# Line work rebalanced between ScalarE and VectorE, inverse line groups regrouped into uniform two-bank units, and the mirrored-row subtraction gathered on GpSimd

A Trainium2 kernel in raw Bass, reviewed for correctness before it was run.

## The reference

~~~python
import numpy as np
import jax
import jax.numpy as jnp
def _softmax(x, axis=-1):
    return jax.nn.softmax(x, axis=axis)
def _gelu(x):
    return jax.nn.gelu(x, approximate=True)
def _silu(x):
    return jax.nn.silu(x)
def _sigmoid(x):
    return jax.nn.sigmoid(x)
def _layernorm(x, axis=-1, eps=1e-5):
    m = jnp.mean(x, axis=axis, keepdims=True)
    v = jnp.var(x, axis=axis, keepdims=True)
    return (x - m) / jnp.sqrt(v + eps)
def _scatter_add(tgt, idx, src, axis=0):
    return tgt.at[idx].add(src)
def _segment_sum(src, seg, n):
    return jax.ops.segment_sum(src, seg, n)
kernel_name = 'mk_conv_seq_d1_conv_nhwc768_a81cee'
def setup_inputs(seed: int = 0):
    np.random.seed(seed)
    _w = jnp.asarray
    def _rec_inputs():
        import jax
        import jax.numpy as jnp
        _gk = jax.random.key(seed)
        x = -4.65e-05 + 0.9999 * jax.random.normal(jax.random.fold_in(_gk, 1), (4, 128, 128, 768), jnp.float32)
        return x
    x = _rec_inputs()
    def _L0_conv_setup():
        import jax, jax.numpy as jnp
        import numpy as np
        B, H, W, C = (4, 128, 128, 768)
        NUM_BLOCKS = 8
        BLOCK = C // NUM_BLOCKS
        HSF = 1
        SCALE = 0.02
        LAMBD = 0.01
        HARD_FRAC = 1.0
        def softshrink(v, lambd):
            return jnp.where(v > lambd, v - lambd, jnp.where(v < -lambd, v + lambd, 0.0))
        key = jax.random.key(seed)
        ks = jax.random.split(key, 5)
        return {'x': jax.random.normal(ks[0], (B, H, W, C), dtype=jnp.float32), 'w1': SCALE * jax.random.normal(ks[1], (2, NUM_BLOCKS, BLOCK, BLOCK * HSF), dtype=jnp.float32), 'b1': SCALE * jax.random.normal(ks[2], (2, NUM_BLOCKS, BLOCK * HSF), dtype=jnp.float32), 'w2': SCALE * jax.random.normal(ks[3], (2, NUM_BLOCKS, BLOCK * HSF, BLOCK), dtype=jnp.float32), 'b2': SCALE * jax.random.normal(ks[4], (2, NUM_BLOCKS, BLOCK), dtype=jnp.float32)}
    _L0_conv_all = _L0_conv_setup()
    _L0_conv_in = {k: v for k, v in _L0_conv_all.items() if k in ('w1', 'b1', 'w2', 'b2', )}
    del _L0_conv_all
    return {
        "x": x,
        "L0_conv_w1": _L0_conv_in["w1"],
        "L0_conv_b1": _L0_conv_in["b1"],
        "L0_conv_w2": _L0_conv_in["w2"],
        "L0_conv_b2": _L0_conv_in["b2"],
    }
def reference(x, L0_conv_w1, L0_conv_b1, L0_conv_w2, L0_conv_b2):
    import jax
    import jax.numpy as jnp
    def _L0_conv_ref(x, w1, b1, w2, b2):
        import jax, jax.numpy as jnp
        import numpy as np
        B, H, W, C = (4, 128, 128, 768)
        NUM_BLOCKS = 8
        BLOCK = C // NUM_BLOCKS
        HSF = 1
        SCALE = 0.02
        LAMBD = 0.01
        HARD_FRAC = 1.0
        def softshrink(v, lambd):
            return jnp.where(v > lambd, v - lambd, jnp.where(v < -lambd, v + lambd, 0.0))
        bias = x
        dtype = x.dtype
        xf = jnp.fft.rfft2(x.astype(jnp.float32), axes=(1, 2), norm='ortho')
        b, h, wf, c = xf.shape
        xf = xf.reshape(b, h, wf, NUM_BLOCKS, BLOCK)
        total_modes = H * W // 2 + 1
        kept = min(int(total_modes * HARD_FRAC), wf)
        xr = jnp.real(xf[:, :, :kept])
        xi = jnp.imag(xf[:, :, :kept])
        o1r = jax.nn.relu(jnp.einsum('bhwni,nio->bhwno', xr, w1[0]) - jnp.einsum('bhwni,nio->bhwno', xi, w1[1]) + b1[0])
        o1i = jax.nn.relu(jnp.einsum('bhwni,nio->bhwno', xi, w1[0]) + jnp.einsum('bhwni,nio->bhwno', xr, w1[1]) + b1[1])
        o2r = jnp.einsum('bhwno,noi->bhwni', o1r, w2[0]) - jnp.einsum('bhwno,noi->bhwni', o1i, w2[1]) + b2[0]
        o2i = jnp.einsum('bhwno,noi->bhwni', o1i, w2[0]) + jnp.einsum('bhwno,noi->bhwni', o1r, w2[1]) + b2[1]
        o2r = softshrink(o2r, LAMBD)
        o2i = softshrink(o2i, LAMBD)
        if kept < wf:
            pad = [(0, 0), (0, 0), (0, wf - kept), (0, 0), (0, 0)]
            o2r = jnp.pad(o2r, pad)
            o2i = jnp.pad(o2i, pad)
        xc = (o2r + 1j * o2i).reshape(b, h, wf, c)
        out = jnp.fft.irfft2(xc, s=(H, W), axes=(1, 2), norm='ortho').astype(dtype)
        return out + bias
    def _gn(v, G=32, eps=1e-5):
        B_, H_, W_, C_ = v.shape
        g = v.reshape(B_, H_, W_, G, C_ // G)
        m = jnp.mean(g, axis=(1, 2, 4), keepdims=True)
        s = jnp.var(g, axis=(1, 2, 4), keepdims=True)
        return ((g - m) / jnp.sqrt(s + eps)).reshape(v.shape)
    def _ln_c(v, eps=1e-6):
        m = jnp.mean(v, axis=-1, keepdims=True)
        s = jnp.var(v, axis=-1, keepdims=True)
        return (v - m) / jnp.sqrt(s + eps)
    def _ln_t(v, eps=1e-5):
        m = jnp.mean(v, axis=-1, keepdims=True)
        s = jnp.var(v, axis=-1, keepdims=True)
        return (v - m) / jnp.sqrt(s + eps)
    def _to_tokens(v):
        B_, H_, W_, C_ = v.shape
        return v.reshape(B_, H_ * W_, C_)
    def _from_tokens(t, like):
        return t.reshape(like.shape)
    x = _L0_conv_ref(x, L0_conv_w1, L0_conv_b1, L0_conv_w2, L0_conv_b2)
    return x
_drawn_inputs = setup_inputs
def setup_inputs(seed=0):
    import zlib
    import numpy as np
    out = dict(_drawn_inputs(seed))
    spreads = {}
    factors = {'L0_conv_b1': 8.0}
    for name, (base, spread) in spreads.items():
        noise = np.random.default_rng([zlib.crc32(name.encode()), seed]).standard_normal(out[name].shape)
        drawn = base * np.exp(spread * noise) if base else spread * noise
        out[name] = jnp.asarray(drawn.astype(out[name].dtype))
    for name, factor in factors.items():
        out[name] = (out[name] * factor).astype(out[name].dtype)
    return out
~~~

## The kernel before

This version passed the check below.

Parts that the change does not touch are left out, as marked.

~~~python
from contextlib import ExitStack
import concourse.bass as bass
from concourse import mybir
ACT = mybir.ActivationFunctionType
ALU = mybir.AluOpType
F32 = mybir.dt.float32
F32R = mybir.dt.float32r
B, H, W, C = 4, 128, 128, 768
NB = 8
CB = C // NB
LAMBD = 0.01
HC = H // 2 + 1
HS = H // 2 - 1
HALF = 64
KW = W // 2 + 1
PAIRS = 2
STEPS = B * NB // PAIRS
BIG = 128
SMALL = 2 * CB - BIG
CUT = BIG - CB
CG = 4
LINE_SIZES = [CG] * 22 + [3, 2, 2, 1]
LINE_GROUPS = [(sum(LINE_SIZES[:i]), n) for i, n in enumerate(LINE_SIZES)]
NG = len(LINE_GROUPS)
assert sum(LINE_SIZES) == CB and NG % 2 == 0
RING = 5
def packer_a(g):
    return "act" if g < RING + 2 or g % 3 == 2 else "dve"
def packer_h(g):
    if g < RING or g in (10, 16, 22):
        return "act"
    return "dve" if g % 2 else "pool"
def mover(g):
    return "dve" if g >= 4 and g % 2 else "act"
def upto(owner, g, who):
    return sum(owner(i) == who for i in range(g + 1))
PACKED_A = {who: upto(packer_a, NG - 1, who) for who in ("act", "dve")}
PACKED_H = {who: upto(packer_h, NG - 1, who) for who in ("act", "dve", "pool")}
MOVED = {who: upto(mover, NG - 1, who) for who in ("act", "dve")}
UNITS = [(g, g + 1) for g in range(0, 22, 2)] + [(g,) for g in range(22, NG)]
NUNITS = len(UNITS)
UNIT_OF = {g: i for i, unit in enumerate(UNITS) for g in unit}
GROUP_PAIRS = ([[(6, 7), (8, 9), (10, 11), (12, 13)], [(0, 64), (14, 15), (16, 17), (18, 19)]]
               + [[(k + i, k + i + 1) for i in range(0, 8, 2)] for k in range(20, 60, 8)]
               + [[(60, 61), (62, 63)], [(2, 3), (4, 5)], [(1, None)]])
NU = len(GROUP_PAIRS)
EDGES = 1
PARTS = [(u, h) for u in range(NU) for h in range(-(-len(GROUP_PAIRS[u]) // 2))]
NP = len(PARTS)
LATE = 12
FOLD_ROWS = 10
FOLDS = -(-HALF // FOLD_ROWS)
FOLD_IN = {1: (0, 1, 2), 2: (3,), 3: (4,), 4: (5,), 5: (6,)}
HG = 5
NF = HC // HG
PLAIN = 4
HEAD = HG * PLAIN
TAIL = H - HEAD
POOL_MINUS = (5, 7, 9, 11)
FIRST_LINES = 22
STORE_AFTER = (1, 3, 5, 7, 9, 11, 12)
LOAD_ROWS = 16
PIECES = HALF // LOAD_ROWS
STORES = 2 * len(STORE_AFTER)
COLS = {}
_at = 0
for _name, _n in (("fwd_w", W), ("fwd_w_odd", W), ("fwd_h", H), ("inv_h", H), ("inv_w_even", W), ("inv_w_odd", W),
                  ("merge_even", H), ("merge_odd", H)):
    COLS[_name] = (_at, _at + _n)
    _at += _n
TABLE = _at
FWD = 2 * W
MIX = {}
# ... lines 74 to 78 left out
MIXED = _at
# ... lines 80 to 145 left out
def build(nc, x, mix, table, out):
    with ExitStack() as ctx:
        def sb(name, shape, dt=F32):
            return ctx.enter_context(nc.sbuf_tensor(name, shape, dt))
        def sem(name):
            return ctx.enter_context(nc.semaphore(name))
# ... lines 152 to 188 left out
        ps = ctx.enter_context(nc.psum_tensor("ps", [128, 8, 512], F32))
# ... lines 190 to 243 left out
        line_pack_sems = {"act": line_packed_act, "dve": line_packed_dve}
        pack_sems = {"act": packed_act, "dve": packed_dve, "pool": packed_pool}
        line_sems = {"act": line_act, "dve": line_dve}
        def mat(name):
# ... lines 248 to 253 left out
        def w1_sources():
            a, b = MIX["w1_small_small"][0], MIX["w1_small_big"][0]
            return ((slice(a, a + 2 * BIG), slice(0, 2 * BIG)), (slice(b, b + BIG), slice(2 * BIG, 3 * BIG)))
        def mix_part(name):
            a, b = MIX[name]
            return wts[:, a:b]
        Z_BANK, BIG_BANK, SMALL_BANK, OUT_BANK = 0, 1, 3, 4
        E_BANK = OUT_BANK + 1
        ROW0_BANK = 4
        def line_bank(stage, g):
            return (g + ROW0_BANK + 1) % 8 if stage == 0 else g % 8
        def row_bank(g):
            return 2 * ((g + 1) % 4)
        def lines_before(q, stage, g):
            return 2 * NG * q + stage * NG + g
        def moved_count(q, g, who):
            return MOVED[who] * q + upto(mover, g, who)
        def wait_moved(engine, q, g):
            who = mover(g)
            engine.wait_ge(line_sems[who], moved_count(q, g, who))
        def batch_of(g):
            return next(i for i, last in enumerate(STORE_AFTER) if g <= last)
        def batch_part(g):
            return 2 if g == NF - 1 else 1
        def wait_batch(engine, q, g):
            engine.wait_ge(batch_ready[batch_of(g)], 2 * q + 4)
        def wait_unit(engine, q, g):
            engine.wait_ge(head_moved, NUNITS * q + UNIT_OF[g] + 1)
            engine.wait_ge(lo_moved, NUNITS * q + UNIT_OF[g] + 1)
        def line_moves(g):
            c, n = LINE_GROUPS[g]
            return (ydg[0:127, :, c:c + n],
                    ps[0:127, line_bank(0, g), 0:n * 128].rearrange("p (c k) -> p k c", c=n))
        def unit_parts(i):
            unit = UNITS[i]
            c, n = LINE_GROUPS[unit[0]]
            bank, n = line_bank(1, unit[0]), n * len(unit)
            d = ps[:, bank:bank + len(unit), 0:n * 128 // len(unit)].rearrange("p b (c k) -> p k (b c)", k=128)
            return slice(c, c + n), d[:, 0:HEAD], d[:, HEAD:H]
        def ucopy_of(g):
            a, b = odd_rows(g)
            return ydg[:, a:b, :] if g < PLAIN else ucopy[:, a - HEAD:b - HEAD, :]
        def fold_rows(i):
            return max(FOLD_ROWS * i, 1), min(FOLD_ROWS * i + FOLD_ROWS, HALF)
        def line_pack_moves(p, g):
            c, n = LINE_GROUPS[g]
            return ring[g % RING][:, 0:n, 0:127], xs[p][:, 1:128, c:c + n].rearrange("p h c -> p c h")
        def pack_moves(g, a=0, b=128):
            c, n = LINE_GROUPS[g]
            return ring[g % RING][:, 0:n, a:b], ydg[:, a:b, c:c + n].rearrange("p k c -> p c k")
        def spectrum(kw):
            if kw in (0, KW - 1):
                return yedge, (0 if kw == 0 else 2)
            return ydg, 2 * kw
        def evens(u):
            return [a for a, _ in GROUP_PAIRS[u]]
        def odds(u):
            return [b for _, b in GROUP_PAIRS[u] if b is not None]
        def part_pairs(u, h):
            return GROUP_PAIRS[u][2 * h:2 * h + 2]
        def halves(u):
            return 2 if odds(u) else 1
        def part_at(u, h):
            return PARTS.index((u, h)) + 1
        def last_part(u):
            return part_at(u, (len(GROUP_PAIRS[u]) - 1) // 2)
        def z_bank(u, what):
            if u < 2 and what != 0:
                return OUT_BANK + 2 * u + (what == "small")
            return Z_BANK
        def out_set(u, h):
            return 1 if u == NU - 2 else h
        def out_banks(u, h):
            bank = OUT_BANK + 2 * out_set(u, h)
            return slice(bank, bank + 2)
        def set_before(u, h):
            return max([part_at(*o) for o in PARTS[:part_at(u, h) - 1] if out_set(*o) == out_set(u, h)], default=0)
        def small_rows(u):
            return BIG if odds(u) else SMALL
        def odd_rows(g):
            return max(HG * g, 1), min(HG * g + HG, H // 2)
        def mirror(t, a, b):
            return t[:, H - a:H - b:-1, :]
        with nc.Block() as block:
            @block.sync
            def _(sp):
                sp.dma_start(tab[:, 0:FWD], table[:, 0:FWD]).then_inc(fwd_loaded, 16)
                def load_x(n, b, p):
                    src = x[bass.ds(b, 1), :, :, bass.ds(n * CB, CB)].rearrange("o h w c -> (o w) h c")
                    for i in range(PIECES):
                        a, e = i * LOAD_ROWS, (i + 1) * LOAD_ROWS
                        for lo, hi in ((a, e + (e == HALF)), (H + 1 - e, H + 1 - max(a, 1))):
                            sp.dma_start(xs[p][:, lo:hi, :], src[:, lo:hi, :]).then_inc(x_loaded[p][i], 16)
                def load_weights(n):
                    sp.dma_start(wts[:], mix[bass.ds(n, 1)].rearrange("o p c -> (o p) c")).then_inc(weights_loaded, 16)
# ... lines 349 to 352 left out
                def step(t, last):
                    for p in range(PAIRS):
                        q = t * PAIRS + p
                        if p == PAIRS - 1 and not last:
                            sp.wait_ge(shrunk, NP * q + NP)
                            load_weights((q + 1) // B)
# ... lines 359 to 361 left out
                        for g in STORE_AFTER:
                            e = HG * (g + 1)
                            wait_batch(sp, q, g)
                            sp.dma_start(dst[:, a:e, :], xs[p][:, a:e, :]).then_inc(stored[p], 16)
                            lo, hi = H - min(e, H // 2) + 1, H - max(a, 1) + 1
                            sp.dma_start(dst[:, lo:hi, :], xs[p][:, lo:hi, :]).then_inc(stored[p], 16)
                            a = e
                        sp.wait_ge(stored[p], (t + 1) * 16 * STORES)
                        if not last:
                            load_x((q + PAIRS) // B, (q + PAIRS) % B, p)
                with sp.Fori(0, STEPS - 1) as t:
                    step(t, False)
                step(STEPS - 1, True)
            @block.tensor
            def _(pe):
                def forward_lines(q, p):
                    pe.wait_ge(uv_ready, NF * q + NF - 3)
                    pe.wait_ge(y_plus, NF * q + PLAIN)
                    pe.wait_ge(pairs_folded, FOLDS * (q + 1))
                    pe.matmul(ps[:, ROW0_BANK, 0:CB], mat("fwd_w"), xs[p][:, 0, :],
                              start=True, stop=True).then_inc(row0_done, 1)
                    for g in range(NG):
                        bank = line_bank(0, g)
                        if g == 7:
                            pe.wait_ge(row0_copied, q + 1)
                        elif g > 7:
                            wait_moved(pe, q, g - 8)
                        elif g % 2:
                            pe.wait_ge(uv_ready, NF * q + NF - 3 + (g + 1) // 2)
                        who = packer_a(g)
                        pe.wait_ge(line_pack_sems[who], PACKED_A[who] * q + upto(packer_a, g, who))
                        for j in range(LINE_GROUPS[g][1]):
                            o = ps[:, bank, j * 128:(j + 1) * 128]
                            slot = ring[g % RING][:, j, :]
                            pe.matmul(o[0:HALF], slot[:, 0:HALF], mat("fwd_w"), start=True, stop=True)
                            mm = pe.matmul(o[HALF:127], slot[:, HALF:127], mat("fwd_w_odd"), start=True, stop=True)
                        mm.then_inc(line_done, 1)
                def inverse_lines(q):
                    for g in range(NG):
                        if g >= 8:
                            wait_unit(pe, q, g - 8)
                        who = packer_h(g)
                        pe.wait_ge(pack_sems[who], PACKED_H[who] * q + upto(packer_h, g, who))
                        if g < RING:
                            pe.wait_ge(tail_packed, RING * q + g + 1)
                        for j in range(LINE_GROUPS[g][1]):
                            mm = pe.matmul(ps[:, line_bank(1, g), j * 128:(j + 1) * 128], ring[g % RING][:, j, :],
                                           mat("inv_h"), start=True, stop=True)
                        mm.then_inc(line_done, 1)
                def lines_moved(q):
                    for who in ("act", "dve"):
                        pe.wait_ge(line_sems[who], moved_count(q, NG - 1, who))
                def fwd_big(q, u, h):
                    if u == EDGES and h == 0:
                        pe.wait_ge(edges_copied, q + 1)
                    if h == 0 and u in (1, 2):
                        pe.wait_ge(zbig_ready, NP * q + part_at(u - 1, 0))
                    elif h == 0 and u > 2:
                        pe.wait_ge(zsmall_ready, NU * q + u)
                    elif u > 1:
# ... lines 422 to 510 left out
                def keep_warm(q, n):
                    pe.wait_ge(zsmall_ready, NU * q + NU)
                    for i in range(n):
                        pe.matmul(ps[:, Z_BANK, 0:H], mat("inv_h"), mat("fwd_h"), start=True, stop=True)
                def split_rows(o, hi, lo, a, b, cols):
                    yh, yl = yhi[:, a:b, cols], ylo[:, a - HEAD:b - HEAD, cols]
                    pe.matmul(o, lo, yh, start=True, stop=False)
                    pe.matmul(o, hi, yh, start=False, stop=False)
                    return pe.matmul(o, hi, yl, start=False, stop=True)
                def odd_part(q, g, cols):
                    a, b = odd_rows(g)
                    o = ps[:, row_bank(g) + 1, 0:(b - a) * CB].rearrange("p (h c) -> p h c", c=CB)[:, :, cols]
                    return split_rows(o, odd_hi[:], odd_lo[:], HC + a - 1, HC + b - 1, cols)
                def even_part(q, g, cols):
                    o = ps[:, row_bank(g), 0:HG * CB].rearrange("p (h c) -> p h c", c=CB)[:, :, cols]
                    a, b = HG * g, HG * g + HG
# ... lines 527 to 529 left out
                def rows(q, g):
                    if g >= 4:
                        pe.wait_ge(uv_ready, NF * q + NF + g - 3)
                    odd_part(q, g, slice(0, CB)).then_inc(v_done, 1)
                    even_part(q, g, slice(0, CB)).then_inc(u_done, 1)
                def first_rows(q):
                    c = LINE_GROUPS[FIRST_LINES][0]
                    wait_unit(pe, q, FIRST_LINES - 1)
                    pe.wait_ge(inv_lo_ready, 1)
                    odd_part(q, 0, slice(0, c))
                    even_part(q, 0, slice(0, c))
                    wait_unit(pe, q, NG - 1)
                    odd_part(q, 0, slice(c, CB)).then_inc(v_done, 1)
                    even_part(q, 0, slice(c, CB)).then_inc(u_done, 1)
                pe.wait_ge(fwd_loaded, 16)
                pe.wait_ge(cleared, 1)
                with pe.Fori(0, STEPS) as t:
                    for p in range(PAIRS):
# ... lines 548 to 581 left out
                        first_rows(q)
                        for g in range(1, NF):
                            rows(q, g)
            @block.scalar
            def _(act):
                def pack_lines(q, p, g):
                    if g >= RING:
                        act.wait_ge(line_done, lines_before(q, 0, g - RING) + 1)
                    act.copy(*line_pack_moves(p, g)).then_inc(line_packed_act, 1)
                def pack(q, g):
                    act.wait_ge(line_done, lines_before(q, 1, g - RING) + 1)
                    act.copy(*pack_moves(g)).then_inc(packed_act, 1)
                def lines(q, p):
                    for g in range(NG):
                        if mover(g) == "act":
                            act.wait_ge(line_done, lines_before(q, 0, g) + 1)
                            act.copy(*line_moves(g)).then_inc(line_act, 1)
                        n = g + RING
                        if n < NG and packer_a(n) == "act":
                            pack_lines(q, p, n)
                def inverse_lines(q):
                    for g in range(NG):
                        n = g + RING
                        if n < NG and packer_h(n) == "act":
                            pack(q, n)
                        if g == UNITS[UNIT_OF[g]][-1]:
                            cols, head, tail = unit_parts(UNIT_OF[g])
                            act.wait_ge(line_done, lines_before(q, 1, g) + 1)
                            act.copy(ydg[:, 0:HEAD, cols], head).then_inc(head_moved, 1)
                            act.copy(yhi[:, HEAD:H, cols], tail).then_inc(hi_moved, 1)
                def move_row0(q):
                    act.wait_ge(row0_done, q + 1)
                    act.copy(row0[:], ps[:, ROW0_BANK, 0:CB]).then_inc(row0_copied, 1)
                    act.wait_ge(row0_copied, q + 1)
                    act.dma_start(ydg[127:128, :, :], row0[:]).then_inc(row0_moved, 16)
                    act.dma_start(yedge[127:128, 0:4:2, :],
                                  row0[0:2]).then_inc(row0_moved, 16)
                def early_pack(q, g):
                    act.wait_ge(shrunk, NP * q + last_part(NU - 3))
                    act.copy(*pack_moves(g, LATE, 128)).then_inc(packed_act, 1)
                def copy_big(q, u, h):
                    act.wait_ge(zbig_done, NP * q + part_at(u, h))
                    if u == 0 and h == 0:
                        act.wait_ge(y_plus, NF * q + NF)
                        wait_batch(act, q - 1, POOL_MINUS[-1])
                    if u >= 2:
                        act.wait_ge(big_mixed, NU * q + u - 1)
                    k, n, m = len(part_pairs(u, h)) * H, len(evens(u)) * H, halves(u)
                    dst = zbig[u % 2][:, 0:m * n].rearrange("p (i n) -> p i n", i=m)[:, :, 2 * h * H:2 * h * H + k]
                    act.copy(dst, ps[:, z_bank(u, h), 0:m * k].rearrange("p (i n) -> p i n", i=m)).then_inc(zbig_ready, 1)
                def round_big(q, u):
                    act.wait_ge(zbig_ready, NP * q + last_part(u))
                    if u:
                        act.wait_ge(split_read, NU * q + u)
                    n = halves(u) * len(evens(u)) * H
                    act.copy(zhi[:, 0:n], zbig[u % 2][:, 0:n]).then_inc(zhi_ready, 1)
                def round_small(q, u):
                    act.wait_ge(zsmall_done, NU * q + u + 1)
                    if u >= 2:
                        act.wait_ge(big_mixed, NU * q + u - 1)
                    n, r = len(GROUP_PAIRS[u]) * H, small_rows(u)
                    act.copy(zsmall_hi[u % 2][0:r, 0:n],
                             ps[0:r, z_bank(u, "small"), 0:n]).then_inc(zsmall_hi_ready, 1)
                def relu(q, u):
                    n, r, m = len(evens(u)) * H, small_rows(u), halves(u)
                    b1 = mix_part("b1")
                    act.wait_ge(big_mixed, NU * q + u + 1)
                    if u:
                        act.wait_ge(hbig_read, NU * q + u)
                    act.activation(hbig[:, 0:m * n].rearrange("p (i n) -> p i n", i=m),
                                   ps[:, BIG_BANK:BIG_BANK + m, 0:n], ACT.Relu, bias=b1[:, 0:1]).then_inc(hbig_ready, 1)
                    act.wait_ge(small_mixed, NU * q + u + 1)
                    if u:
                        act.wait_ge(mix2_done, NP * q + last_part(u - 1))
                    act.activation(hsmall[0:r, 0:n], ps[0:r, SMALL_BANK, 0:n], ACT.Relu,
                                   bias=b1[0:r, 1:2]).then_inc(hsmall_ready, 1)
                def step(t, last):
                    for p in range(PAIRS):
# ... lines 660 to 687 left out
                        act.copy(ydg[:, 0:2, :].rearrange("p k c -> p (k c)"),
                                 ps[:, E_BANK, 0:2 * CB]).then_inc(merged, 1)
                        for g in range(2, RING):
                            early_pack(q, g)
# ... lines 692 to 694 left out
                        if not (last and p == PAIRS - 1):
                            act.wait_ge(pairs_folded, FOLDS * (q + 2))
                            act.wait_ge(line_done, lines_before(q + 1, 0, 0))
                            for g in range(RING):
                                pack_lines(q + 1, 1 - p, g)
                act.wait_ge(cleared, 1)
                act.wait_ge(pairs_folded, FOLDS)
                for g in range(RING):
                    pack_lines(0, 0, g)
                act.wait_ge(table_loaded, 16)
                act.copy(odd_hi[:], mat("inv_w_odd"))
                act.copy(even_hi[:], mat("inv_w_even")).then_inc(inv_hi_ready, 1)
                with act.Fori(0, STEPS - 1) as t:
                    step(t, False)
                step(STEPS - 1, True)
            @block.vector
            def _(dve):
                def fold(q, p, i):
                    a, b = fold_rows(i)
                    xp, xm = xs[p][:, a:b, :], mirror(xs[p], a, b)
                    if i == FOLDS - 1:
                        edges = xs[p][:, 0:HALF + 1:HALF, :]
                        dve.tensor_tensor(edges, edges, edges, ALU.add)
                    dve.tensor_tensor(xp, xp, xm, ALU.add).then_inc(pair_sums, 1)
                    dve.wait_ge(pair_sums, FOLDS * q + i + 1)
                    dve.scalar_tensor_tensor(xm, xm, -2.0, xp, ALU.mult, ALU.add).then_inc(pairs_folded, 1)
                def pack_lines(q, p, g):
                    dve.wait_ge(line_done, lines_before(q, 0, g - RING) + 1)
                    dve.tensor_copy(*line_pack_moves(p, g)).then_inc(line_packed_dve, 1)
                def pack(q, g):
                    dve.wait_ge(line_done, lines_before(q, 1, g - RING) + 1)
                    dve.tensor_copy(*pack_moves(g)).then_inc(packed_dve, 1)
                def lines(q, p):
                    for g in range(NG):
                        if mover(g) == "dve":
                            dve.wait_ge(line_done, lines_before(q, 0, g) + 1)
                            dve.tensor_copy(*line_moves(g)).then_inc(line_dve, 1)
                        n = g + RING
                        if n < NG and packer_a(n) == "dve":
                            pack_lines(q, p, n)
                def inverse_lines(q):
                    for g in range(NG):
                        n = g + RING
                        if n < NG and packer_h(n) == "dve":
                            pack(q, n)
                        if g == UNITS[UNIT_OF[g]][-1]:
                            cols, _, tail = unit_parts(UNIT_OF[g])
                            dve.wait_ge(hi_moved, NUNITS * q + UNIT_OF[g] + 1)
                            dve.tensor_tensor(ylo[:, :, cols], tail, yhi[:, HEAD:H, cols],
                                              ALU.subtract).then_inc(lo_moved, 1)
                def copy_edges(q):
                    for who in ("act", "dve"):
                        dve.wait_ge(line_sems[who], moved_count(q, NG - 1, who))
                    dve.tensor_copy(yedge[0:HALF, 0:4:2, :], ydg[0:HALF, 0:2, :])
                    dve.tensor_copy(yedge[HALF:127, 1:4:2, :], ydg[HALF:127, 0:2, :]).then_inc(edges_copied, 1)
                def split_weights(t):
                    dve.wait_ge(w1hi_ready, t + 1)
                    for w, to in w1_sources():
                        mm = dve.tensor_tensor(w1lo[:, w], wts[:, w], w1hi[:, to], ALU.subtract)
                    mm.then_inc(w1lo_ready, 1)
                def remainder(q, u):
                    dve.wait_ge(zhi_ready, NU * q + u + 1)
                    n = halves(u) * len(evens(u)) * H
                    dve.tensor_tensor(zlo[:, 0:n], zbig[u % 2][:, 0:n], zhi[:, 0:n], ALU.subtract).then_inc(zlo_ready, 1)
                    n, r = len(GROUP_PAIRS[u]) * H, small_rows(u)
                    dve.wait_ge(zsmall_hi_ready, NU * q + u + 1)
                    dve.tensor_tensor(zsmall_lo[u % 2][0:r, 0:n], ps[0:r, z_bank(u, "small"), 0:n],
                                      zsmall_hi[u % 2][0:r, 0:n], ALU.subtract).then_inc(zsmall_ready, 1)
                def shrink(q, u, h):
                    pairs, m = part_pairs(u, h), halves(u)
                    ne, at = len(pairs), part_at(u, h)
                    n = m * ne * 2 * CB
                    v, c = biased[at % 2][:, 0:n], clamped[:, 0:n]
                    def parts(t):
                        return t.rearrange("p (i k c) -> p i k c", i=m, c=2 * CB)
                    d = ps[:, out_banks(u, h), 0:ne * 2 * CB][:, 0:m].rearrange("p i (k c) -> p i k c", c=2 * CB)
                    b2 = mix_part("b2").rearrange("p (i k c) -> p i k c", i=1, k=1).broadcast_to([128, m, ne, 2 * CB])
                    dve.wait_ge(mix2_done, NP * q + at)
                    if at > 1:
                        dve.wait_ge(shrunk, NP * q + at - 1)
                    else:
                        dve.wait_ge(y_plus, NF * q + NF)
                    dve.tensor_tensor(parts(v), d, b2, ALU.add).then_inc(bias_done, 1)
                    dve.wait_ge(bias_done, NP * q + at)
                    dve.tensor_scalar(c, v, LAMBD, -LAMBD, ALU.min, ALU.max).then_inc(clamp_done, 1)
                    dve.wait_ge(clamp_done, NP * q + at)
                    first = 0
                    if (u, h) == (EDGES, 0):
                        dve.tensor_tensor(edge[:], parts(v)[:, :, 0, :], parts(c)[:, :, 0, :], ALU.subtract)
                        first = 1
                    lo = 2 * pairs[first][0]
                    dst = ydg[:, lo:lo + 2 * m * (ne - first), :].rearrange("p (k i r) c -> p i k (r c)", i=m, r=2)
                    dve.tensor_tensor(dst, parts(v)[:, :, first:ne, :], parts(c)[:, :, first:ne, :],
                                      ALU.subtract).then_inc(shrunk, 1)
                def add_halves(q, p, g):
                    a, b = odd_rows(g)
                    xm = mirror(xs[p], a, b)
                    u, v = (ps[:, row_bank(g) + i, 0:HG * CB].rearrange("p (h c) -> p h c", c=CB) for i in (0, 1))
                    dve.wait_ge(v_done, NF * q + g + 1)
                    dve.scalar_tensor_tensor(xm, xm, 0.5, v[:, 0:b - a, :], ALU.mult, ALU.add)
                    dve.wait_ge(u_done, NF * q + g + 1)
                    lo = a - HG * g
                    for h in (0, HALF):
                        if HG * g <= h < HG * g + HG:
                            dve.scalar_tensor_tensor(xs[p][:, h, :], xs[p][:, h, :], 0.5, u[:, h - HG * g, :],
                                                     ALU.mult, ALU.add)
                    dve.scalar_tensor_tensor(ucopy_of(g), xs[p][:, a:b, :], 0.5, u[:, lo:lo + b - a, :],
                                             ALU.mult, ALU.add).then_inc(uv_ready, 1)
                def subtract(q, p, g):
                    a, b = odd_rows(g)
                    xm = mirror(xs[p], a, b)
                    dve.wait_ge(y_plus, NF * q + NF + g + 1)
                    dve.tensor_tensor(xm, ucopy_of(g), xm, ALU.subtract).then_inc(batch_ready[batch_of(g)], batch_part(g))
                def wait_loaded(p, times, i):
                    a, b = fold_rows(i)
                    for piece in range(a // LOAD_ROWS, (b - 1) // LOAD_ROWS + 1):
                        dve.wait_ge(x_loaded[p][piece], times * 32)
                def fold_in(q, t, p, it):
                    for i in FOLD_IN[it]:
                        wait_loaded(1 - p, t + 1 + p, i)
                        fold(q + 1, 1 - p, i)
                def to_mixing(q, t, p):
                    lines(q, p)
                    copy_edges(q)
                    if p == 0:
# ... lines 820 to 822 left out
                def step(t, last):
                    for p in range(PAIRS):
                        q = t * PAIRS + p
                        fold_next = not (last and p == PAIRS - 1)
                        if fold_next:
                            fold_in(q, t, p, 1)
                        for it in range(2, NU + 2):
                            if it < NU:
                                remainder(q, it)
                            for h in range(2):
                                if (it - 2, h) in PARTS:
                                    shrink(q, it - 2, h)
                            if it in FOLD_IN and fold_next:
                                fold_in(q, t, p, it)
                        dve.wait_ge(merged, q + 1)
                        dve.wait_ge(shrunk, NP * q + NP)
                        for g in range(RING):
                            dve.tensor_copy(*pack_moves(g, 0, LATE)).then_inc(tail_packed, 1)
                        inverse_lines(q)
                        for g in range(NF + 2):
                            if g < NF:
                                add_halves(q, p, g)
                            if g >= 2 and g - 2 not in POOL_MINUS:
                                subtract(q, p, g - 2)
                        if fold_next:
                            to_mixing(q + 1, t + p, 1 - p)
                dve.memset(yedge[:], 0.0).then_inc(cleared, 1)
                dve.memset(clamped[0:1, 0:1], 0.0).then_inc(uv_ready, NF)
                dve.memset(clamped[0:1, 1:2], 0.0).then_inc(y_plus, NF)
                for i, ready in enumerate(batch_ready):
                    dve.memset(clamped[0:1, 2 + i:3 + i], 0.0).then_inc(ready, 2)
                dve.wait_ge(uv_ready, NF)
                dve.wait_ge(y_plus, NF)
                for ready in batch_ready:
                    dve.wait_ge(ready, 2)
                dve.wait_ge(cleared, 1)
# ... lines 859 to 862 left out
                dve.wait_ge(inv_hi_ready, 1)
                dve.tensor_tensor(odd_lo[:], mat("inv_w_odd"), odd_hi[:], ALU.subtract)
                dve.tensor_tensor(even_lo[:], mat("inv_w_even"), even_hi[:], ALU.subtract).then_inc(inv_lo_ready, 1)
                with dve.Fori(0, STEPS - 1) as t:
                    step(t, False)
                step(STEPS - 1, True)
            @block.gpsimd
            def _(pool):
                def pack(q, g):
                    pool.wait_ge(line_seen, PACKED_H["pool"] * q + upto(packer_h, g, "pool"))
                    pool.wait_ge(line_done, lines_before(q, 1, g - RING) + 1)
                    pool.tensor_tensor(turn[:], turn[:], turn[:], ALU.mult).then_inc(line_seen, 1)
                    pool.tensor_copy(*pack_moves(g)).then_inc(packed_pool, 1)
                def add(q, p, g):
                    a, b = odd_rows(g)
                    pool.wait_ge(uv_ready, NF * q + NF + g + 1)
                    pool.tensor_tensor(xs[p][:, a:b, :], ucopy_of(g), mirror(xs[p], a, b), ALU.add).then_inc(y_plus, 1)
                def subtract(q, p, g):
                    a, b = odd_rows(g)
                    xm = mirror(xs[p], a, b)
                    pool.wait_ge(y_plus, NF * q + NF + g + 1)
                    pool.tensor_tensor(xm, ucopy_of(g), xm, ALU.subtract).then_inc(batch_ready[batch_of(g)], 1)
                def step(t):
                    for p in range(PAIRS):
                        q = t * PAIRS + p
                        for g in range(RING, NG):
                            if packer_h(g) == "pool":
                                pack(q, g)
                        for g in range(NF):
                            add(q, p, g)
                            if g in POOL_MINUS:
                                subtract(q, p, g)
                pool.memset(turn[:], 0.0).then_inc(line_seen, 1)
                pool.wait_ge(line_seen, 1)
                with pool.Fori(0, STEPS) as t:
                    step(t)
def kernel(x, L0_conv_w1, L0_conv_b1, L0_conv_w2, L0_conv_b2):
    import numpy as np
    import concourse.bacc as bacc
    from concourse.bass_utils import run_bass_kernel_spmd
    nc = bacc.Bacc("TRN2", target_bir_lowering=False, num_devices=1)
    arrays = {"x": x, "mix": mixing_layout(L0_conv_w1, L0_conv_b1, L0_conv_w2, L0_conv_b2),
              "table": transform_table()}
    arrays = {name: np.ascontiguousarray(a) for name, a in arrays.items()}
    args = [nc.dram_tensor(f"in_{name}", a.shape, mybir.dt.from_np(a.dtype), kind="ExternalInput").ap()
            for name, a in arrays.items()]
    out = nc.dram_tensor("out", (B, H, W, C), F32, kind="ExternalOutput").ap()
# ... lines 910 to 913 left out
~~~

## The change

The change shifts load between engines around the FFT line stages. The last line groups become four groups of two lines, so that every inverse unit is a pair of PSUM banks moved by one copy per part, and the row stage can start on the first 80 columns. The packers and movers of the forward lines are redistributed between ScalarE and VectorE. All subtractions for the mirrored output rows move to GpSimd next to the additions, and the waits that protect `ydg` and `ucopy` now follow the batch semaphores.

~~~diff
--- before.py
+++ after.py
@@ -18,27 +18,31 @@
 BIG = 128
 SMALL = 2 * CB - BIG
 CUT = BIG - CB
 CG = 4
-LINE_SIZES = [CG] * 22 + [3, 2, 2, 1]
+LINE_SIZES = [CG] * 22 + [2] * 4
 LINE_GROUPS = [(sum(LINE_SIZES[:i]), n) for i, n in enumerate(LINE_SIZES)]
 NG = len(LINE_GROUPS)
 assert sum(LINE_SIZES) == CB and NG % 2 == 0
 RING = 5
 def packer_a(g):
-    return "act" if g < RING + 2 or g % 3 == 2 else "dve"
+    if g < 18:
+        return "act" if g < RING + 2 or g % 3 else "dve"
+    return "act" if g % 3 == 2 else "dve"
 def packer_h(g):
     if g < RING or g in (10, 16, 22):
         return "act"
     return "dve" if g % 2 else "pool"
 def mover(g):
-    return "dve" if g >= 4 and g % 2 else "act"
+    if g < 14:
+        return "act" if g < 4 or g % 3 == 2 else "dve"
+    return "dve" if g % 2 else "act"
 def upto(owner, g, who):
     return sum(owner(i) == who for i in range(g + 1))
 PACKED_A = {who: upto(packer_a, NG - 1, who) for who in ("act", "dve")}
 PACKED_H = {who: upto(packer_h, NG - 1, who) for who in ("act", "dve", "pool")}
 MOVED = {who: upto(mover, NG - 1, who) for who in ("act", "dve")}
-UNITS = [(g, g + 1) for g in range(0, 22, 2)] + [(g,) for g in range(22, NG)]
+UNITS = [(g, g + 1) for g in range(0, NG, 2)]
 NUNITS = len(UNITS)
 UNIT_OF = {g: i for i, unit in enumerate(UNITS) for g in unit}
 GROUP_PAIRS = ([[(6, 7), (8, 9), (10, 11), (12, 13)], [(0, 64), (14, 15), (16, 17), (18, 19)]]
                + [[(k + i, k + i + 1) for i in range(0, 8, 2)] for k in range(20, 60, 8)]
@@ -55,10 +59,9 @@
 NF = HC // HG
 PLAIN = 4
 HEAD = HG * PLAIN
 TAIL = H - HEAD
-POOL_MINUS = (5, 7, 9, 11)
-FIRST_LINES = 22
+FIRST_LINES = 20
 STORE_AFTER = (1, 3, 5, 7, 9, 11, 12)
 LOAD_ROWS = 16
 PIECES = HALF // LOAD_ROWS
 STORES = 2 * len(STORE_AFTER)
@@ -286,11 +289,18 @@
                     ps[0:127, line_bank(0, g), 0:n * 128].rearrange("p (c k) -> p k c", c=n))
         def unit_parts(i):
             unit = UNITS[i]
             c, n = LINE_GROUPS[unit[0]]
-            bank, n = line_bank(1, unit[0]), n * len(unit)
-            d = ps[:, bank:bank + len(unit), 0:n * 128 // len(unit)].rearrange("p b (c k) -> p k (b c)", k=128)
-            return slice(c, c + n), d[:, 0:HEAD], d[:, HEAD:H]
+            bank, m = line_bank(1, unit[0]), len(unit)
+            d = ps[:, bank:bank + m, 0:n * 128]
+            if n == CG:
+                d = d.rearrange("p b (c k) -> p k (b c)", k=128)
+            else:
+                d = d.rearrange("p b (c k) -> p k b c", k=128)
+            def taken(t):
+                t = t[:, :, c:c + m * n]
+                return t if n == CG else t.rearrange("p k (b c) -> p k b c", b=m)
+            return taken, d[:, 0:HEAD], d[:, HEAD:H]
         def ucopy_of(g):
             a, b = odd_rows(g)
             return ydg[:, a:b, :] if g < PLAIN else ucopy[:, a - HEAD:b - HEAD, :]
         def fold_rows(i):
@@ -375,9 +385,9 @@
             @block.tensor
             def _(pe):
                 def forward_lines(q, p):
                     pe.wait_ge(uv_ready, NF * q + NF - 3)
-                    pe.wait_ge(y_plus, NF * q + PLAIN)
+                    wait_batch(pe, q - 1, PLAIN - 1)
                     pe.wait_ge(pairs_folded, FOLDS * (q + 1))
                     pe.matmul(ps[:, ROW0_BANK, 0:CB], mat("fwd_w"), xs[p][:, 0, :],
                               start=True, stop=True).then_inc(row0_done, 1)
                     for g in range(NG):
@@ -604,12 +614,12 @@
                         n = g + RING
                         if n < NG and packer_h(n) == "act":
                             pack(q, n)
                         if g == UNITS[UNIT_OF[g]][-1]:
-                            cols, head, tail = unit_parts(UNIT_OF[g])
+                            taken, head, tail = unit_parts(UNIT_OF[g])
                             act.wait_ge(line_done, lines_before(q, 1, g) + 1)
-                            act.copy(ydg[:, 0:HEAD, cols], head).then_inc(head_moved, 1)
-                            act.copy(yhi[:, HEAD:H, cols], tail).then_inc(hi_moved, 1)
+                            act.copy(taken(ydg[:, 0:HEAD, :]), head).then_inc(head_moved, 1)
+                            act.copy(taken(yhi[:, HEAD:H, :]), tail).then_inc(hi_moved, 1)
                 def move_row0(q):
                     act.wait_ge(row0_done, q + 1)
                     act.copy(row0[:], ps[:, ROW0_BANK, 0:CB]).then_inc(row0_copied, 1)
                     act.wait_ge(row0_copied, q + 1)
@@ -622,9 +632,9 @@
                 def copy_big(q, u, h):
                     act.wait_ge(zbig_done, NP * q + part_at(u, h))
                     if u == 0 and h == 0:
                         act.wait_ge(y_plus, NF * q + NF)
-                        wait_batch(act, q - 1, POOL_MINUS[-1])
+                        wait_batch(act, q - 1, NF - 1)
                     if u >= 2:
                         act.wait_ge(big_mixed, NU * q + u - 1)
                     k, n, m = len(part_pairs(u, h)) * H, len(evens(u)) * H, halves(u)
                     dst = zbig[u % 2][:, 0:m * n].rearrange("p (i n) -> p i n", i=m)[:, :, 2 * h * H:2 * h * H + k]
@@ -737,11 +747,11 @@
                         n = g + RING
                         if n < NG and packer_h(n) == "dve":
                             pack(q, n)
                         if g == UNITS[UNIT_OF[g]][-1]:
-                            cols, _, tail = unit_parts(UNIT_OF[g])
+                            taken, _, tail = unit_parts(UNIT_OF[g])
                             dve.wait_ge(hi_moved, NUNITS * q + UNIT_OF[g] + 1)
-                            dve.tensor_tensor(ylo[:, :, cols], tail, yhi[:, HEAD:H, cols],
+                            dve.tensor_tensor(taken(ylo), tail, taken(yhi[:, HEAD:H, :]),
                                               ALU.subtract).then_inc(lo_moved, 1)
                 def copy_edges(q):
                     for who in ("act", "dve"):
                         dve.wait_ge(line_sems[who], moved_count(q, NG - 1, who))
@@ -772,9 +782,9 @@
                     dve.wait_ge(mix2_done, NP * q + at)
                     if at > 1:
                         dve.wait_ge(shrunk, NP * q + at - 1)
                     else:
-                        dve.wait_ge(y_plus, NF * q + NF)
+                        wait_batch(dve, q - 1, NF - 1)
                     dve.tensor_tensor(parts(v), d, b2, ALU.add).then_inc(bias_done, 1)
                     dve.wait_ge(bias_done, NP * q + at)
                     dve.tensor_scalar(c, v, LAMBD, -LAMBD, ALU.min, ALU.max).then_inc(clamp_done, 1)
                     dve.wait_ge(clamp_done, NP * q + at)
@@ -799,13 +809,8 @@
                             dve.scalar_tensor_tensor(xs[p][:, h, :], xs[p][:, h, :], 0.5, u[:, h - HG * g, :],
                                                      ALU.mult, ALU.add)
                     dve.scalar_tensor_tensor(ucopy_of(g), xs[p][:, a:b, :], 0.5, u[:, lo:lo + b - a, :],
                                              ALU.mult, ALU.add).then_inc(uv_ready, 1)
-                def subtract(q, p, g):
-                    a, b = odd_rows(g)
-                    xm = mirror(xs[p], a, b)
-                    dve.wait_ge(y_plus, NF * q + NF + g + 1)
-                    dve.tensor_tensor(xm, ucopy_of(g), xm, ALU.subtract).then_inc(batch_ready[batch_of(g)], batch_part(g))
                 def wait_loaded(p, times, i):
                     a, b = fold_rows(i)
                     for piece in range(a // LOAD_ROWS, (b - 1) // LOAD_ROWS + 1):
                         dve.wait_ge(x_loaded[p][piece], times * 32)
@@ -838,13 +843,10 @@
                         dve.wait_ge(shrunk, NP * q + NP)
                         for g in range(RING):
                             dve.tensor_copy(*pack_moves(g, 0, LATE)).then_inc(tail_packed, 1)
                         inverse_lines(q)
-                        for g in range(NF + 2):
-                            if g < NF:
-                                add_halves(q, p, g)
-                            if g >= 2 and g - 2 not in POOL_MINUS:
-                                subtract(q, p, g - 2)
+                        for g in range(NF):
+                            add_halves(q, p, g)
                         if fold_next:
                             to_mixing(q + 1, t + p, 1 - p)
                 dve.memset(yedge[:], 0.0).then_inc(cleared, 1)
                 dve.memset(clamped[0:1, 0:1], 0.0).then_inc(uv_ready, NF)
@@ -880,19 +882,18 @@
                 def subtract(q, p, g):
                     a, b = odd_rows(g)
                     xm = mirror(xs[p], a, b)
                     pool.wait_ge(y_plus, NF * q + NF + g + 1)
-                    pool.tensor_tensor(xm, ucopy_of(g), xm, ALU.subtract).then_inc(batch_ready[batch_of(g)], 1)
+                    pool.tensor_tensor(xm, ucopy_of(g), xm, ALU.subtract).then_inc(batch_ready[batch_of(g)], batch_part(g))
                 def step(t):
                     for p in range(PAIRS):
                         q = t * PAIRS + p
                         for g in range(RING, NG):
                             if packer_h(g) == "pool":
                                 pack(q, g)
                         for g in range(NF):
                             add(q, p, g)
-                            if g in POOL_MINUS:
-                                subtract(q, p, g)
+                            subtract(q, p, g)
                 pool.memset(turn[:], 0.0).then_inc(line_seen, 1)
                 pool.wait_ge(line_seen, 1)
                 with pool.Fori(0, STEPS) as t:
                     step(t)
~~~

## The check

The check is the build for the chip, then a run in the instruction-level simulator with its race detector on. The run must end, and the outputs must be finite and agree with the reference within bounds. The ways it can end:

A. it passes
B. a data race: two accesses to the same memory (SBUF, PSUM or DRAM) that nothing orders, a PSUM bank conflict among them
C. a semaphore race: a wait that different increments can meet, or an increment or clear that is not ordered with a wait and can change what the wait sees
D. deadlock or hang: instructions wait on each other for ever, whether the build finds the cycle, the simulator stops, or the run times out
E. NaN or inf turns up in an output or on the way
F. wrong values: finite, but they differ from the reference by more than the check allows
G. a read of memory that was never written or still holds another tile's data, or an access out of bounds
H. the build refuses the kernel: no space, an operand or instruction that the hardware rules do not allow, or a check of the builder such as low-precision accumulation
I. the chip stops the program with an error

## The review, before the run

**1. Reuse of `ydg` and `ucopy` after the move to GpSimd (highest risk).** Every `subtract` now reads `ucopy_of(g)` on Pool. VectorE program order therefore no longer protects those bytes.

- For g < 4 the bytes are `ydg` rows 1..19. The next writers are the forward `line_moves` and the `row0` DMA. Both follow PE work issued after `wait_batch(pe, q - 1, PLAIN - 1)`.
- `batch_of(3)` is 1, so the PE waits for `batch_ready[1]` to reach 2(q-1)+4 = 2q+2. That is the initial 2 plus 2 per finished trip, so subtractions 2 and 3 of trip q-1 are done. At q = 0 the memset's 2 satisfies it.
- Subtractions 0 and 1 feed `batch_ready[0]` and are covered by Pool's in-order completion. The earlier version appears to rely on the same property: ScalarE waited only for the batch of group 11 to cover Pool's 5, 7 and 9.
- For g >= 4, `copy_big` and the first `shrink` now wait on `NF - 1`. That is `batch_ready[6]` >= 2q+2, which is subtraction 12, Pool's last reader in the trip. The other visible mixing buffers are written after `copy_big(q,0,0)`, by ScalarE order or through `zhi_ready` and `mix2_done`.

**2. Batch counts.** Batches 0..5 get 1+1 per trip. Batch 6 gets `batch_part(12)` = 2, and Pool's `subtract` now uses `batch_part(g)`. The store's wait of 2q+4 equals 2 + 2(q+1). Each subtraction waits for its own addition through `y_plus`. Rows 0 and 64, written by VectorE, precede the `uv_ready` increment that Pool's `add` waits for.

**3. Forward line owners.**

- `packer_a` gives VectorE groups 9, 12, 15, 18, 19, 21, 22, 24, 25 (9) and ScalarE 17. Groups 0..4 stay on ScalarE, as the preloads need.
- `mover` gives 13 to each engine. All waits derive from `upto`, and each engine handles its groups in rising order.
- From group 8 on, group g waits for the pack of g (which needs line g-5) and the move of g-8; groups 0 to 7 wait for their pack and some of them for `uv_ready` or `row0_copied`, which come from work before them. There is no cycle.
- Ring slots are rewritten only after `line_done` of g-5, whichever engine packs.

**4. Inverse units.**

- There are 13 pairs, so `NUNITS` is 13, and one increment each of `head_moved`, `hi_moved` and `lo_moved` per pair matches.
- Units (22,23) and (24,25) use banks 6–7 and 0–1. No pair wraps.
- With n = 2 the two banks cannot merge into one column stride, so `"p b (c k) -> p k b c"` is used. The source tail is [128,108,2,2] and `taken` yields the same shape over columns c..c+4. The columns are 88..91 and 92..95.
- This gives three free dimensions. VectorE `tensor_tensor` already writes such a pattern in `shrink` (`p i k (r c)`). The ScalarE copy with three free dimensions has no visible precedent, but the Trainium skill's SBUF page describes a 4-D operand layout.
- ScalarE and VectorE do not read a unit's banks together: VectorE waits for `hi_moved`, after both ScalarE copies.

**5. Early first rows.**

- `LINE_GROUPS[20][0]` is 80. `wait_unit(pe, q, 19)` covers units 0..9, which are columns 0..79.
- `row_bank(0)` is 2, so the PE writes banks 2 and 3. Unit 9 (groups 18, 19) was their last reader and has been waited for. The units still in flight sit in banks 4–7, 0 and 1, so the collision rule of the Trainium skill's PSUM page is kept.
- The PE reads columns 0..79 of `yhi`/`ylo` while later units write 80..95. The bytes are disjoint, as with the former cut at 88.
- The second column range restarts only after the first range's three-matmul group is complete.

**6. Deadlock.** Pool's subtraction waits only for its own earlier addition, which needs VectorE's `add_halves` and the PE rows. VectorE no longer waits for Pool inside the row loop. PE forward of q+1 comes after all rows of q. No loop closes.

**7. Numerics.** The same fp32 subtraction runs on another engine, and Pool already used mirrored operands in `add` and in four subtractions. No PSUM operand reaches Pool.

The place that deserves the least trust is the replaced wait set (`forward_lines`, `copy_big`, `shrink`). It depends on Pool completing in order and on buffer aliasing declared in lines not shown. The ScalarE three-dimension copy comes next.

Chances: A 86%, B 6%, C 1%, D 2%, E 0.5%, F 1.5%, G 0.5%, H 2%, I 0.5%.

Forecast: A.

## The result

The version passed the check. It also gave the right result on a Trainium2 chip.

## Which parts matter

Each of these was run through the same check:

- the change without its part at lines 776 to 807 (from `dve.wait_ge(y_plus, NF * q + NF)`) of the kernel before: passed the check

## Why

**The reuse of `ydg` and `ucopy`.** Moving the remaining subtractions to Pool removes the VectorE program order that used to protect their input. For g < 4 that input is `ydg` rows 1 to 19, next written by the forward `line_moves` and the `row0` DMA.

The old PE wait, `pe.wait_ge(y_plus, NF * q + PLAIN)`, shows only that addition 3 of the trip before is done. Subtraction 3 follows that addition, and no remaining wait in the printed forward path mentions Pool. Left alone, and as far as the printed lines show, the old wait would have let ScalarE overwrite rows Pool may still read, which is a data race (not run).

The new `wait_batch(pe, q - 1, PLAIN - 1)` asks `batch_ready[1]` for 2(q-1)+4 = 2q+2. That is the initial 2 plus the increments of subtractions 2 and 3 in each of q finished trips. Subtractions 0 and 1 come earlier in Pool's queue on the same partitions.

**The rest of `ucopy`.** `wait_batch(act, q - 1, NF - 1)` in `copy_big` waits for subtraction 12, Pool's last reader in the trip. Which buffers share bytes with `ucopy` is declared in lines not printed.

**The first `shrink`.** One run restored `dve.wait_ge(y_plus, NF * q + NF)` here, together with the `subtract` definition on VectorE that nothing calls any more. It passed, so the batch wait at this place is not needed for the check.

The printed code gives a reason. In `step`, `remainder(q, 2)` precedes the shrink of u = 0. It waits `zhi_ready` for `NU * q + 3`. `round_big` makes that increment only after `zbig_ready` has counted the trip's `copy_big(q, 0, 0)`, which already waited for subtraction 12.

**The counts.** Batch 6 holds group 12 alone, and `batch_part(12)` supplies 2. Had Pool's `subtract` kept its increment of 1, `batch_ready[6]` would stand at 3 after the first trip. The store's wait for 2·0+4 = 4 and the same wait in the next trip's `copy_big` would then never be met, and the program would hang (not run).

**The units.** Groups 22 to 25 hold two lines each. With four lines a bank is full, 4·128 = 512, so bank and line merge into one stride. With two lines 2·128 = 256, so they do not. The code therefore keeps `"p k b c"` for that case, and `taken` splits columns 88..91 and 92..95 the same way. The pairs lie in banks 6–7 and 0–1 and do not wrap. There are 13 units and one increment per unit of `head_moved`, `hi_moved` and `lo_moved`.

**The early first rows.** `row_bank(0)` is 2, so the PE writes banks 2 and 3, last used by groups 18 and 19. With `FIRST_LINES = 20`, `wait_unit(pe, q, 19)` waits for exactly that unit. A value of 18 would have waited only as far as groups 16 and 17 and written banks that could still be read (not run).

**The owner tables.** `packer_a` gives ScalarE 17 groups and VectorE 9, and `mover` gives 13 to each. The printed waits on the packers' and movers' semaphores take their values from `upto`, so counts follow the tables. A pack of g needs line g-5 and a bank needs the move of g-8, so every dependency points backwards.

**What is not settled.** Only one part was taken back by itself. Whether the PE and `copy_big` waits are each necessary rests on reading. No timing is shown, so the evidence does not say whether the new balance is faster.

## On a chip

The version gave the right result on a Trainium2 chip, so the result itself is not left open; how close Pool's late subtractions come to the next writers of `ydg` is not shown. The Trainium skill's GPSIMD Engine Reference says consecutive Pool instructions do not hold the eight cores together; here `subtract` waits on `y_plus` for its own addition, and both work on the same partitions.

## The review in hindsight

The forecast of A was right. The deciding step was the count for the moved subtractions: "the PE waits for `batch_ready[1]` to reach 2(q-1)+4 = 2q+2", matched to the increments of finished trips and to Pool's order. The check that batch 6 still receives 2 closed one way to hang.

One point could have gone further. The review put `shrink` beside `forward_lines` and `copy_big` in the "replaced wait set" as the place to trust least. The run with the old wait back in `shrink` passed, so the check does not need that third wait to name the batch. The review had the links in hand when it wrote "by ScalarE order or through `zhi_ready` and `mix2_done`". Following `remainder(q, 2)` back to `copy_big(q, 0, 0)` would have shown the wait to be redundant.

## What to carry to other kernels

When the last reader of a shared buffer moves to another engine, list every wait that guarded the buffer and ask whether it names the new last read or only an earlier step of the same chain. Recount each semaphore's increments per trip under the new owner, above all where one batch is smaller than the others. Follow the waits already made earlier on the same engine as well: here a run with one new wait put back to its old form passed, and the printed waits show that the ordering was already there.
